# A change to a kernel

A Trainium2 kernel in raw Bass. Each change is traced through the code before it is run; then its result is given, and at the end why.

## The inputs

From the reference program:

~~~python
kernel_name = 'mk_xattn_seq_d2_seqx_r8_d2b663'
~~~

The reference program's inputs, by name, type and shape:

~~~text
x: float32 [32, 128, 128]
ctx_1024: float32 [32, 128, 128]
itok_BxS_0_255: int32 [32, 128]
mask_BxS2_if1: int32 [32, 128]
L0_xattn_Wq: float32 [128, 128]
L0_xattn_bq: float32 [128]
L0_xattn_Wk: float32 [128, 128]
L0_xattn_bk: float32 [128]
L0_xattn_Wv: float32 [128, 128]
L0_xattn_bv: float32 [128]
L0_xattn_Wo: float32 [128, 128]
L0_xattn_bo: float32 [128]
L0_xattn_ln_gamma: float32 [128]
L0_xattn_ln_beta: float32 [128]
L1_xattn_gamma_q: float32 [128]
L1_xattn_gamma_kv: float32 [128]
L1_xattn_Wq: float32 [128, 128]
L1_xattn_Wk: float32 [128, 128]
L1_xattn_Wv: float32 [128, 128]
L1_xattn_Wo: float32 [128, 128]
~~~

## The kernel

This version passes the check below. Parts that the changes do not touch are left out, as marked.

~~~python
from contextlib import ExitStack
import concourse.bass as bass
from concourse import mybir
ALU = mybir.AluOpType
ACT = mybir.ActivationFunctionType
AX = mybir.AxisListType
F32 = mybir.dt.float32
BF16 = mybir.dt.bfloat16
I32 = mybir.dt.int32
LN_EPS = 1e-5
RMS_EPS = 1.1920929e-07
DEN_EPS = 1e-6
MASKED = -1e9
GROUP = 4
UNROLL = 2 * GROUP
TERMS = 6
# ... lines 17 to 19 left out
    def __init__(self, base, it=None):
        self.base, self.it = base, it
        self.s = base % GROUP
    def b(self, lag):
        return Count(self.base + lag, UNROLL, self.it)
    def g(self, lag):
        return Count(self.base // GROUP + lag, UNROLL // GROUP, self.it)
class Count:
    def __init__(self, first, stride, it):
        self.first, self.stride, self.it = first, stride, it
    def within(self, n):
        return 0 <= self.first < n
    def value(self, times=1, plus=0):
        v = self.first * times + plus
        if self.it is None:
            return max(v, 0)
        assert v > 0
        return v + self.it * (self.stride * times)
    def half(self):
        return Count(self.first // 2, self.stride // 2, self.it)
def xattn_kernel(nc, x, xT_in, ctx, cT_in, idx, mask, w_qk, w_rest, cols_in, rows_in, out):
    B, S, D = x.shape
    H = 16
    HD = D // H
    T = H // 2
    NG = B // GROUP
    GT = GROUP * S
    E_ROWS = TERMS * HD
    MASK_ROW = 2 * E_ROWS
    M_ROW = MASK_ROW + 1
    A_ROWS = MASK_ROW + 1
    B_ROWS = M_ROW + 2
# ... lines 52 to 58 stand in the diff
    with es:
        def sb(name, shape, dt=F32):
            return es.enter_context(nc.sbuf_tensor(name, shape, dt))
        def sem(name):
            return es.enter_context(nc.semaphore(name))
        def sems(name, n):
            return [sem(f"{name}{i}") for i in range(n)]
        q_scr = [nc.dram_tensor(f"q_scr{i}", [TERMS, D, GT], BF16).ap() for i in range(2)]
        k_scr = [nc.dram_tensor(f"k_scr{i}", [TERMS, D, GT], BF16).ap() for i in range(2)]
        ident = sb("ident", [P, P])
        wqk = sb("wqk", [P, 2, P])
        wrest = sb("wrest", [P, 6, P])
        woT, wq1T, wo1T = wrest[:, 3, :], wrest[:, 4, :], wrest[:, 5, :]
        cols = sb("cols", [P, 5])
        rows_bc = sb("rows_bc", [P, 3, P])
        ones = sb("ones", [2, GT], BF16)
# ... lines 75 to 78 left out
        eps = sb("eps", [P, GROUP + 2])
        xT = [sb(f"xT{i}", [P, GT]) for i in range(2)]
        cTk = [sb(f"cTk{i}", [P, GT]) for i in range(2)]
# ... lines 82 to 87 left out
        keep = sb("keep", [P, GT])
        mrow = sb("mrow", [1, GT], BF16)
        q3 = sb("q3", [P, 3, GT], BF16)
        k3 = sb("k3", [P, 3, GT], BF16)
        rq = sb("rq", [P, GT])
        kf = sb("kf", [P, GT])
        rk = sb("rk", [P, GT])
        qst = [sb(f"qst{i}", [P, T, 2, GT], BF16) for i in range(2)]
        kst = [sb(f"kst{i}", [P, T, GT], BF16) for i in range(2)]
# ... lines 97 to 102 left out
        negmax = sb("negmax", [P, H])
        m_hi = sb("m_hi", [H, P], BF16)
        m_lo = sb("m_lo", [H, P], BF16)
        probs = [sb(f"probs{i}", [P, CH, 4 * P]) for i in range(2)]
        pvs = sb("pvs", [P, 2, P])
        rden = sb("rden", [P, T, 2])
        on = sb("on", [P, P])
        onT = sb("onT", [P, P])
        xb = [sb(f"xb{i}", [P, P]) for i in range(2)]
        y = sb("y", [P, P])
# ... lines 113 to 119 stand in the diff
        sq_c = sb("sq_c", [P, P])
        sq_x = sb("sq_x", [P, P])
        xssq = sb("xssq", [P, 1])
        floor = sb("floor", [P, 1])
        x1T = sb("x1T", [P, P])
        q1 = sb("q1", [P, P])
        prodk = sb("prodk", [P, 3 * H, HD])
        s48 = sb("s48", [P, 3 * H])
        w48 = sb("w48", [P, 3, H])
        den = sb("den", [P, H])
        denm = sb("denm", [P, H])
        rec = sb("rec", [P, H])
        wn = sb("wn", [P, 3, H])
        prodv = sb("prodv", [P, 3, P])
        o1a = sb("o1a", [P, P])
        o1 = sb("o1", [P, P])
        o1T = sb("o1T", [P, P])
        def bank(name):
            return es.enter_context(nc.psum_tensor(name, [P, 512], F32))
        ps_a = [bank("ps_a0"), bank("ps_a1")]
        ps_b = [bank("ps_b0"), bank("ps_b1")]
        ps_tok = bank("ps_tok")
        ps_prep = bank("ps_prep")
# ... lines 143 to 148 stand in the diff
        idx_in, xres_in = sems("idx_in", 2), sems("xres_in", 2)
        q_ps, q_hi, q_r, q_mid, q_lo = [sem(n) for n in ("q_ps", "q_hi", "q_r", "q_mid", "q_lo")]
        k_ps, k_f, k_hi, k_r, k_mid, k_lo = [sem(n) for n in ("k_ps", "k_f", "k_hi", "k_r", "k_mid", "k_lo")]
        keep_ok, mrow_ok = sem("keep_ok"), sem("mrow_ok")
        q_written, k_written = sem("q_written"), sem("k_written")
        q_stacked, k_stacked = sems("q_stacked", 2), sems("k_stacked", 2)
        cssq_ok, cms_ok, crs_ok = sem("cssq_ok"), sem("cms_ok"), sem("crs_ok")
        onehot_ok, onehot2_ok = sem("onehot_ok"), sem("onehot2_ok")
        vkv_ps, v_ok, kv1_ok = sem("vkv_ps"), sem("v_ok"), sem("kv1_ok")
# ... lines 158 to 165 stand in the diff
            "selk_ps", "prodk_ok", "s48_ok", "w48_ok", "den_ok", "denm_ok", "rec_ok", "wn_ok")]
        selv_ps, prodv_ok, o1_ok, o1T_ps, o1T_ok, wo1_ps, out_ok = [sem(n) for n in (
            "selv_ps", "prodv_ok", "o1_ok", "o1T_ps", "o1T_ok", "wo1_ps", "out_ok")]
        out_stored = sems("out_stored", 2)
        FIRST, LOOP, LAST = -2 * GROUP, UNROLL, B + GROUP
        LOOPS = (B - 2 * GROUP - LOOP) // UNROLL
        def run(eng, step):
            for n in range(FIRST, LOOP):
                step(Step(n))
            with eng.Fori(0, LOOPS) as it:
# ... lines 176 to 186 left out
        def bcast_of(tensor, g):
            at = g.value(GT)
            flat = tensor.rearrange("(a b) s -> a (b s)", a=1)
            part = flat[:, at:at + GT] if g.it is None else flat[:, bass.ds(at, GT)]
            return part.to_broadcast([P, GT])
        block = es.enter_context(nc.Block())
        @block.sync
        def _(sp):
            sp.dma_start(wqk[:, :, :], w_qk).then_inc(wqk_in, 16)
            def write_scratch(scr, parts, runs, repeat, done):
                for i, (t0, n) in enumerate(runs):
                    src = parts[:, i:i + 1, :].to_broadcast([P, n, GT]) if repeat else parts[:, 0:n, :]
# ... lines 199 to 204 stand in the diff
                sp.dma_start(maskb[p][:, :], bcast_of(mask, g)).then_inc(mask_in[p], 16)
            def load_context(g, p):
                sp.dma_start(cg[p][:, :, :], rows_of(ctx, g)).then_inc(c_in[p], 16)
            def step(st):
                s = st.s
                if st.it is None and st.base == FIRST:
                    for g in range(2):
                        load_group(Count(g, 0, None), g)
# ... lines 213 to 218 stand in the diff
                b, g = st.b(1), st.g(1)
                if b.within(B):
                    qs = qst[(b.first // GROUP) % 2]
                    at = (b.first % GROUP) * S
                    for i, (m, ok) in enumerate(((m_hi, m_hi_ok), (m_lo, m_lo_ok))):
                        if i == 1 and s == 0 and g.within(NG):
                            sp.wait_ge(q_written, g.value(48, 48))
                        sp.wait_ge(ok, b.value(plus=1))
                        sp.dma_start(qs[M_ROW + i:M_ROW + i + 1, :, :, at:at + S].rearrange("p t e n -> p (t e) n"),
# ... lines 228 to 241 stand in the diff
                                     head_rows(k_scr[p], e)).then_inc(k_stacked[p], 16)
                    sp.wait_ge(mrow_ok, g.value(plus=1))
                    sp.dma_start(kst[p][MASK_ROW:MASK_ROW + 1, :, :],
                                 mrow[0:1, None, :].to_broadcast([1, T, GT])).then_inc(k_stacked[p], 16)
                    if g.first >= 2 or g.it is not None:
                        sp.wait_ge(vkv_ps, g.value(GROUP, -GROUP))
                    sp.dma_start(cTv[p][:, :], columns_of(cT_in, g)).then_inc(cv_in[p], 16)
                g = st.g(2)
# ... lines 250 to 259 stand in the diff
                    sp.wait_ge(onehot2_ok, g.value(plus=-1))
                    sp.wait_ge(onehot_ok, g.value(plus=-1))
                    sp.dma_start(idxb[p][:, :], bcast_of(idx, g)).then_inc(idx_in[p], 16)
                g = st.g(1)
                if s == 2 and g.within(NG):
                    sp.wait_ge(xb_ok, g.value(GROUP, -GROUP))
                    sp.dma_start(xres[g.first % 2][:, :, :], rows_of(x, g)).then_inc(xres_in[g.first % 2], 16)
                g = st.g(-1)
                if s == 3 and g.within(NG):
                    sp.wait_ge(out_ok, g.value(GROUP, GROUP))
                    sp.dma_start(rows_of(out, g), outg[g.first % 2][:, :, :]).then_inc(out_stored[g.first % 2], 16)
# ... lines 271 to 274 left out
        def _(pool):
            setup = [0]
            def alone(ins):
                ins.then_inc(pool_setup, 1)
                setup[0] += 1
                pool.wait_ge(pool_setup, setup[0])
            pool.memset(ones[:, :], 1.0).then_inc(ones_ok, 1)
            pool.memset(qst[1][0:2 * E_ROWS, :, :, :].rearrange("p t e n -> p (t e n)").bitcast(F32), 0.0).then_inc(qst_zero, 1)
            alone(pool.memset(ident[:, :], 0.0))
            alone(pool.affine_select(out=ident[:, :], in_=ident[:, :], compare_op=ALU.not_equal, fill=1.0,
                                     base=0, pattern=[[-1, P]], channel_multiplier=1))
            alone(pool.iota(pos[:, :], pattern=[[-1, 3]], base=1, channel_multiplier=1,
                            allow_small_or_imprecise_dtypes=True))
            alone(pool.memset(eps[:, 0:GROUP], RMS_EPS))
# ... lines 289 to 294 stand in the diff
                    v = vpad[i][:, :, :].rearrange("p (t e) c -> p t e c", e=2)
                    alone(pool.memset(v[:, :, e, 16 + HD * e:16 + HD * (e + 1)], 1.0))
            pool.sem_inc(vpad_ok, 1)
            def power(dst, base, n, ok):
                return pool.tensor_tensor(dst, base, m_half[:, 0:n], ALU.pow).then_inc(ok, 1)
            def step(st):
                s = st.s
                b = st.b(-2)
                if b.within(B):
                    pool.wait_ge(t1_ok, b.value(plus=1))
                    pool.tensor_tensor(t2[:, :], t1[:, :], rows_bc[:, 1, :], ALU.mult).then_inc(t2_ok, 1)
# ... lines 306 to 318 stand in the diff
                    pool.wait_ge(idx_in[hot_g.first % 2], hot_g.half().value(16, 16))
                    pool.wait_ge(selv_ps, hot_g.value(GROUP, -GROUP))
                b = st.b(0)
                if b.within(B):
                    g = st.g(0)
                    if s == 0:
                        pool.wait_ge(xres_in[g.first % 2], g.half().value(16, 16))
                    if b.first == 0:
# ... lines 327 to 332 stand in the diff
                    if j == 1:
                        hot_j.then_inc(onehot_ok, 1)
                g = st.g(1)
                p = g.first % 2
                if s == 0 and g.within(NG):
                    pool.wait_ge(cssq_ok, g.value(GROUP, GROUP))
                    pool.tensor_tensor(cms[:, :], cssq[p][:, :], eps[:, 0:GROUP], ALU.add).then_inc(cms_ok, 1)
                    pool.wait_ge(cms_ok, g.value(plus=1))
                    pool.wait_ge(kv1_ok, g.value(GROUP, -GROUP))
                    power(crs[p][:, :], cms[:, :], GROUP, crs_ok)
                g = st.g(2)
# ... lines 344 to 370 stand in the diff
            pe.wait_ge(wqk_in, 16)
            def step(st):
                s = st.s
                cur, ahead, after = st.b(0), st.b(2), st.b(-1)
                def scores_kq(c):
# ... lines 376 to 378 left out
                    if c == 0:
                        pe.wait_ge(m_stacked, cur.value(32, 32))
# ... lines 381 to 431 left out
                def to_tokens():
                    if after.within(B):
                        pe.wait_ge(pvs_ok, after.value(plus=1))
                        for half in range(2):
                            last = nc.tensor.transpose(ps_tok[:, P * half:P * (half + 1)], pvs[:, half, :], ident[:, :])
                        last.then_inc(tok_ps, 1)
                def to_features():
                    if after.within(B):
                        pe.wait_ge(on_ok, after.value(plus=1))
                        nc.tensor.transpose(ps_tok[:, 0:P], on[:, :], ident[:, :]).then_inc(onT_ps, 1)
                def out_proj0():
                    if after.within(B):
                        pe.wait_ge(onT_ok, after.value(plus=1))
                        nc.tensor.matmul(ps_tok[:, 0:P], onT[:, :], woT, start=True, stop=True).then_inc(wo_ps, 1)
                def l1_transpose():
# ... lines 447 to 462 stand in the diff
                    if which == 0:
# ... lines 464 to 469 stand in the diff
                    for j in range(3):
                        last = nc.tensor.matmul(ps_sel[:, P * j:P * (j + 1)],
                                                onehot[(b.first // GROUP) % 2][:, j, i * S:(i + 1) * S],
                                                kv1[b.first % 4][:, P * which:P * (which + 1)], start=True, stop=True)
                    last.then_inc(done, 1)
                def l1_out_transpose():
                    b = st.b(-3)
                    if b.within(B):
                        pe.wait_ge(o1_ok, b.value(plus=1))
                        if st.b(-2).within(B):
                            pe.wait_ge(q1_ok, st.b(-2).value(plus=1))
                        else:
                            pe.wait_ge(out_ok, b.value())
                        nc.tensor.transpose(ps_l1[:, 0:P], o1[:, :], ident[:, :]).then_inc(o1T_ps, 1)
# ... lines 484 to 488 left out
                def project_ctx():
                    b = st.b(1)
                    if not b.within(B):
                        return
                    i, p = b.first % GROUP, (b.first // GROUP) % 2
                    gb = Step(st.base - 1, st.it).g(2)
                    if s == 1 and gb.within(NG):
                        pe.wait_ge(q_r, gb.value(plus=1))
                    elif s == 2 and gb.within(NG):
                        pe.wait_ge(k_f, gb.value(plus=1))
                    else:
                        pe.wait_ge(kv1_ok, b.value())
                    if i == 0:
                        gh = Count(b.first // GROUP, UNROLL // GROUP, b.it).half()
                        pe.wait_ge(cv_in[p], gh.value(16, 16))
                    nc.tensor.matmul(ps_prep[:, 0:3 * P], cTv[p][:, i * S:(i + 1) * S],
                                     wrest[:, 0:3, :], start=True, stop=True).then_inc(vkv_ps, 1)
                def group_piece():
                    g = st.g(2)
                    if s > 1 or not g.within(NG):
                        return
# ... lines 510 to 561 stand in the diff
                act.activation(kv, kv, ACT.Copy, scale=cols[:, 4:5])
                act.activation(wq1T, wq1T, ACT.Copy, scale=cols[:, 3:4]).then_inc(wt_ok, 1)
            def step(st):
                s = st.s
                cur = st.b(0)
                g2 = st.g(2)
                def exps(c):
                    if cur.within(B):
                        act.wait_ge(b_ps, cur.value(4, c + 1))
                        if c == 0:
                            act.wait_ge(pv_ps, cur.value(plus=-1))
                        act.activation(probs[cur.first % 2][:, c, :], ps_b[c % 2][:, :], ACT.Exp, scale=SCALE).then_inc(exp_ok, 1)
# ... lines 574 to 587 stand in the diff
                    p, i = gb.first % 2, b.first % GROUP
                    if i == 0:
                        act.wait_ge(c_in[p], gb.half().value(16, 16))
# ... lines 591 to 606 stand in the diff
                        act.wait_ge(vpad_ok, 1)
                    act.wait_ge(vkv_ps, b.value(plus=1))
                    act.wait_ge(pv_ps, b.value(plus=-1))
                    v = vpad[b.first % 2][:, :, :].rearrange("p (t e) c -> p t e c", e=2)
# ... lines 611 to 640 stand in the diff
                    act.wait_ge(crs_ok, gb.value(plus=1))
# ... lines 642 to 651 stand in the diff
                    act.activation(q3[:, 0, :], ps_prep[:, :], ACT.Identity, bias=cols[:, 0:1]).then_inc(q_hi, 1)
            run(act, step)
# ... lines 654 to 660 stand in the diff
                ahead = st.b(2)
# ... lines 662 to 667 stand in the diff
                        dve.wait_ge(a_ps, ahead.value(4, c + 1))
                        if c == 0:
# ... lines 670 to 676 stand in the diff
                    dve.wait_ge(tok_ps, a.value(plus=1))
                    nc.vector.reciprocal(rden[:, :, :], pair[:, :, 16:32:HD]).then_inc(rden_ok, 1)
                    dve.wait_ge(rden_ok, a.value(plus=1))
                    dve.wait_ge(onT_ps, a.value())
                    nc.vector.tensor_tensor(on[:, :].rearrange("p (t e d) -> p t e d", e=2, d=HD),
# ... lines 682 to 687 stand in the diff
                    nc.vector.tensor_scalar(keep[:, :], maskb[g2.first % 2][:, :], 0.0, None, ALU.not_equal).then_inc(keep_ok, 1)
                if s == 2 and g2.within(NG):
# ... lines 690 to 692 left out
                    nc.vector.tensor_scalar(mrow[0:1, :], maskb[g2.first % 2][0:1, :], 0.0, MASKED / SCALE, ALU.is_equal, ALU.mult).then_inc(mrow_ok, 1)
                g = st.g(1)
                if s == 3 and g.within(NG):
                    if g.first == 0:
                        dve.wait_ge(pool_setup, SETUP_OPS)
# ... lines 698 to 712 stand in the diff
                    dve.wait_ge(q1_ok, b.value(plus=1))
                    nc.vector.tensor_tensor(prodk[:, :, :].rearrange("p (j h) d -> p j (h d)", j=3),
# ... lines 715 to 724 stand in the diff
                    dve.wait_ge(wo1_ps, c.value(plus=1))
                    if c.first % GROUP == 0:
# ... lines 727 to 742 stand in the diff
                                                   in1=s48[:, :], op0=ALU.max, op1=ALU.mult).then_inc(w48_ok, 1)
                    dve.wait_ge(w48_ok, b.value(plus=1))
                    nc.vector.tensor_reduce(den[:, :], w48[:, :, :].rearrange("p j h -> p h j"), AX.X, ALU.add).then_inc(den_ok, 1)
                max_low()
                if b.within(B):
                    dve.wait_ge(den_ok, b.value(plus=1))
                    dve.wait_ge(floor_ok, b.value(plus=1))
# ... lines 750 to 778 stand in the diff
_ROWS = ('L0_xattn_bo', 'L0_xattn_ln_gamma', 'L0_xattn_ln_beta')
def kernel(**inputs):
# ... lines 781 to 786 left out
    shape, D = x.shape, x.shape[-1]
# ... lines 788 to 811 left out
~~~

## The check

Each version is built for the chip and then run in the instruction-level simulator with its race detector on. The run must end, and the outputs must be finite and agree with the reference within bounds. A version can fail by a data race, a semaphore race, a deadlock, NaN or inf, wrong values, a read of memory that it has not written, or a refusal by the build. The simulator fills memory that was never written with NaN and refuses most reads of bytes that still belong to an earlier tile. The race detector takes semaphore waits and drains, with what follows from them, as order. Queue order serves between TensorE's matmuls and transposes, except in the row-tile case below; on another engine it does not order a compute instruction's write after an earlier compute instruction's read, whatever the distance. It also counts as data races, when nothing orders them, two engines on one PSUM bank and 32-partition quadrant, reads included; two matmuls from different row tiles of one tiling mode into one bank and quadrant; and two Pool instructions in which different Q7 cores both read or both write the same 16 partitions, the cores being counted from each operand's start partition. A wait on an engine's compute instruction covers its earlier compute instructions. Most reads of SBUF or PSUM bytes last written under another tensor's name are refused, padding included.

## Change 1, to the kernel above

~~~diff
--- before.py
+++ after.py
@@ -52,7 +52,7 @@
     CH = 4
     SCALE = float(HD) ** -0.5
     FLOOR_SCALE = DEN_EPS * HD
-    SETUP_OPS = 13
+    SETUP_OPS = 14
     P = 128
     assert S == P and D == P and NG >= 8 and NG % 2 == 0
     es = ExitStack()
@@ -113,7 +113,10 @@
         bn = sb("bn", [P, 6])
         mv = sb("mv", [P, 2])
         ve = sb("ve", [P, 1])
+        nmu = sb("nmu", [P, 1])
         rstd = sb("rstd", [P, 1])
+        nmr = sb("nmr", [P, 1])
+        zero = sb("zero", [P, 1])
         t1 = sb("t1", [P, P])
         t2 = sb("t2", [P, P])
         x1 = [sb(f"x1_{i}", [P, P]) for i in range(4)]
@@ -143,6 +146,7 @@
         ps_l1 = bank("ps_l1")
         ps_sel = bank("ps_sel")
         wqk_in, wrest_in, vec_in, ones_in = sem("wqk_in"), sem("wrest_in"), sem("vec_in"), sem("ones_in")
+        rows_ok = sem("rows_ok")
         pool_setup, ones_ok, qst_zero, vpad_ok = sem("pool_setup"), sem("ones_ok"), sem("qst_zero"), sem("vpad_ok")
         wt_ok, bv_ok, c0_ps, c0_ok = sem("wt_ok"), sem("bv_ok"), sem("c0_ps"), sem("c0_ok")
         x_in, ck_in, cv_in, c_in, mask_in = [sems(n, 2) for n in ("x_in", "ck_in", "cv_in", "c_in", "mask_in")]
@@ -158,8 +162,8 @@
         a_ps, a_max, mT_ps, m_hi_ok, m_lo_ok, m_stacked = [sem(n) for n in ("a_ps", "a_max", "mT_ps", "m_hi_ok", "m_lo_ok", "m_stacked")]
         b_ps, exp_ok, pv_ps, pvs_ok = sem("b_ps"), sem("exp_ok"), sem("pv_ps"), sem("pvs_ok")
         tok_ps, rden_ok, on_ok, onT_ps, onT_ok, wo_ps = [sem(n) for n in ("tok_ps", "rden_ok", "on_ok", "onT_ps", "onT_ok", "wo_ps")]
-        xb_ok, y_ok, bn_ok, mv_ok, ve_ok, rstd_ok, t1_ok, t2_ok, x1_ok = [sem(n) for n in (
-            "xb_ok", "y_ok", "bn_ok", "mv_ok", "ve_ok", "rstd_ok", "t1_ok", "t2_ok", "x1_ok")]
+        xb_ok, y_ok, bn_ok, mv_ok, ve_ok, nmu_ok, rstd_ok, nmr_ok, t1_ok, t2_ok, x1_ok = [sem(n) for n in (
+            "xb_ok", "y_ok", "bn_ok", "mv_ok", "ve_ok", "nmu_ok", "rstd_ok", "nmr_ok", "t1_ok", "t2_ok", "x1_ok")]
         xssq_ok, floor_ok, o1a_ok = sem("xssq_ok"), sem("floor_ok"), sem("o1a_ok")
         x1T_ps, x1T_ok, q1_ps, q1_ok = sem("x1T_ps"), sem("x1T_ok"), sem("q1_ps"), sem("q1_ok")
         selk_ps, prodk_ok, s48_ok, w48_ok, den_ok, denm_ok, rec_ok, wn_ok = [sem(n) for n in (
@@ -199,6 +203,10 @@
                     sp.dma_start(scr[t0:t0 + n].rearrange("t r n -> r t n"), src).then_inc(done, 16)
             def head_rows(scr, e):
                 return scr[:, HD * T * e:HD * T * (e + 1), :].rearrange("t (d a) n -> t d (a n)", a=T)
+            def stack_q(p):
+                for e in range(2):
+                    sp.dma_start(qst[p][E_ROWS * e:E_ROWS * (e + 1), :, e, :],
+                                 head_rows(q_scr[p], e)).then_inc(q_stacked[p], 16)
             def load_group(g, p):
                 sp.dma_start(xT[p][:, :], columns_of(xT_in, g)).then_inc(x_in[p], 16)
                 sp.dma_start(cTk[p][:, :], columns_of(cT_in, g)).then_inc(ck_in[p], 16)
@@ -213,6 +221,14 @@
                     sp.dma_start(wrest[:, :, :], w_rest).then_inc(wrest_in, 16)
                     for g in range(2):
                         load_context(Count(g, 0, None), g)
+                    sp.wait_ge(ones_ok, 1)
+                    for i in range(2):
+                        sp.dma_start(qst[i][MASK_ROW:MASK_ROW + 1, :, :, :].rearrange("p t e n -> p (t e) n"),
+                                     ones[0:1, None, :].to_broadcast([1, 2 * T, GT])).then_inc(ones_in, 16)
+                        sp.dma_start(kst[i][M_ROW:M_ROW + 2, :, :],
+                                     ones[0:2, None, :].to_broadcast([2, T, GT])).then_inc(ones_in, 16)
+                    sp.dma_start(rows_bc[:, :, :].rearrange("p a n -> p (a n)"),
+                                 rows_in.rearrange("(b a) n -> b (a n)", b=1).to_broadcast([P, 3 * P])).then_inc(rows_ok, 16)
                 g = st.g(2)
                 if s == 0 and g.first >= 2 and g.within(NG):
                     load_group(g, g.first % 2)
@@ -228,14 +244,9 @@
                                      m[:, :]).then_inc(m_stacked, 16)
                 p = g.first % 2
                 if s == 0 and g.within(NG):
-                    if not b.within(B):
-                        sp.wait_ge(q_written, g.value(48, 48))
-                    if st.it is None:
-                        sp.wait_ge(qst_zero, 2)
                     sp.wait_ge(b_ps, g.value(4 * GROUP, -4 * GROUP))
-                    for e in range(2):
-                        sp.dma_start(qst[p][E_ROWS * e:E_ROWS * (e + 1), :, e, :],
-                                     head_rows(q_scr[p], e)).then_inc(q_stacked[p], 16)
+                    if st.it is not None or g.first > 0:
+                        stack_q(p)
                     sp.wait_ge(k_written, g.value(48, 48))
                     for e in range(2):
                         sp.dma_start(kst[p][E_ROWS * e:E_ROWS * (e + 1), :, :].rearrange("p t n -> p (t n)"),
@@ -250,10 +261,14 @@
                 if s == 0 and g.first >= 2 and g.within(NG):
                     load_context(g, g.first % 2)
                 p = g.first % 2
+                if st.it is None and st.base == FIRST + 2:
+                    sp.wait_ge(q_written, 48)
+                    sp.wait_ge(qst_zero, 2)
+                    stack_q(p)
                 if s == 1 and g.within(NG):
                     sp.wait_ge(q_lo, g.value(plus=1))
                     write_scratch(q_scr[p], q3, Q_RUNS, True, q_written)
-                if s == 2 and g.within(NG):
+                if s == 3 and g.within(NG):
                     sp.wait_ge(k_lo, g.value(plus=1))
                     write_scratch(k_scr[p], k3, K_RUNS, False, k_written)
                 if s == 3 and g.within(NG):
@@ -289,6 +304,7 @@
             alone(pool.memset(eps[:, GROUP:GROUP + 1], FLOOR_SCALE * RMS_EPS))
             alone(pool.memset(eps[:, GROUP + 1:GROUP + 2], LN_EPS))
             alone(pool.memset(m_half[:, :], -0.5))
+            alone(pool.memset(zero[:, :], 0.0))
             for i in range(2):
                 alone(pool.memset(vpad[i][:, :, :], 0.0))
                 for e in range(2):
@@ -306,13 +322,6 @@
                     pool.wait_ge(t2_ok, b.value(plus=1))
                     pool.wait_ge(out_ok, b.value(plus=-3))
                     pool.tensor_tensor(x1[b.first % 4][:, :], t2[:, :], rows_bc[:, 2, :], ALU.add).then_inc(x1_ok, 1)
-                b = st.b(-3)
-                if b.within(B):
-                    pool.wait_ge(prodv_ok, b.value(plus=1))
-                    pool.tensor_tensor(o1a[:, :], prodv[:, 0, :], prodv[:, 1, :], ALU.add).then_inc(o1a_ok, 1)
-                    pool.wait_ge(o1a_ok, b.value(plus=1))
-                    pool.wait_ge(o1T_ps, b.value())
-                    pool.tensor_tensor(o1[:, :], o1a[:, :], prodv[:, 2, :], ALU.add).then_inc(o1_ok, 1)
                 hot_g = st.g(1) if s == 3 else st.g(0)
                 hot = s in (3, 0) and hot_g.within(NG)
                 if s == 3 and hot:
@@ -327,6 +336,13 @@
                         pool.wait_ge(c0_ok, 1)
                     pool.wait_ge(y_ok, b.value(plus=-1))
                     pool.tensor_tensor(xb[b.first % 2][:, :], xres[g.first % 2][:, s, :], c0[:, :], ALU.add).then_inc(xb_ok, 1)
+                b = st.b(-3)
+                if b.within(B):
+                    pool.wait_ge(prodv_ok, b.value(plus=1))
+                    pool.tensor_tensor(o1a[:, :], prodv[:, 0, :], prodv[:, 1, :], ALU.add).then_inc(o1a_ok, 1)
+                    pool.wait_ge(o1a_ok, b.value(plus=1))
+                    pool.wait_ge(o1T_ps, b.value())
+                    pool.tensor_tensor(o1[:, :], o1a[:, :], prodv[:, 2, :], ALU.add).then_inc(o1_ok, 1)
                 if hot:
                     p, j = hot_g.first % 2, (0 if s == 3 else 1)
                     hot_j = pool.tensor_scalar(onehot[p][:, j, :], idxb[p][:, :], pos[:, j:j + 1], None, ALU.is_equal)
@@ -344,27 +360,31 @@
                 if s == 1 and g.within(NG):
                     pool.wait_ge(q_mid, g.value(plus=1))
                     pool.tensor_tensor(q3[:, 2, :], rq[:, :], q3[:, 1, :], ALU.subtract).then_inc(q_lo, 1)
+                if s == 3 and g.within(NG):
+                    pool.wait_ge(k_mid, g.value(plus=1))
+                    pool.tensor_tensor(k3[:, 2, :], rk[:, :], k3[:, 1, :], ALU.subtract).then_inc(k_lo, 1)
+                b = st.b(-2)
+                if b.within(B):
+                    pool.wait_ge(xssq_ok, b.value(plus=1))
+                    pool.wait_ge(denm_ok, b.value())
+                    pool.tensor_tensor(floor[:, :], xssq[:, :], eps[:, GROUP:GROUP + 1], ALU.add).then_inc(floor_ok, 1)
+                b = st.b(-1)
+                if b.within(B):
+                    pool.wait_ge(mv_ok, b.value(plus=1))
+                    pool.tensor_tensor(ve[:, :], mv[:, 1:2], eps[:, GROUP + 1:GROUP + 2], ALU.add).then_inc(ve_ok, 1)
+                    pool.wait_ge(nmr_ok, b.value())
+                    pool.tensor_tensor(nmu[:, :], zero[:, :], mv[:, 0:1], ALU.subtract).then_inc(nmu_ok, 1)
+                    pool.wait_ge(ve_ok, b.value(plus=1))
+                    pool.wait_ge(t1_ok, b.value())
+                    power(rstd[:, :], ve[:, :], 1, rstd_ok)
+                    pool.wait_ge(nmu_ok, b.value(plus=1))
+                    pool.wait_ge(rstd_ok, b.value(plus=1))
+                    pool.tensor_tensor(nmr[:, :], nmu[:, :], rstd[:, :], ALU.mult).then_inc(nmr_ok, 1)
+                g = st.g(2)
                 if s == 2 and g.within(NG):
                     pool.wait_ge(k_hi, g.value(plus=1))
                     pool.wait_ge(k_mid, g.value())
                     pool.tensor_tensor(rk[:, :], kf[:, :], k3[:, 0, :], ALU.subtract).then_inc(k_r, 1)
-                b = st.b(-2)
-                if b.within(B):
-                    pool.wait_ge(xssq_ok, b.value(plus=1))
-                    pool.wait_ge(denm_ok, b.value())
-                    pool.tensor_tensor(floor[:, :], xssq[:, :], eps[:, GROUP:GROUP + 1], ALU.add).then_inc(floor_ok, 1)
-                b = st.b(-1)
-                if b.within(B):
-                    pool.wait_ge(mv_ok, b.value(plus=1))
-                    pool.tensor_tensor(ve[:, :], mv[:, 1:2], eps[:, GROUP + 1:GROUP + 2], ALU.add).then_inc(ve_ok, 1)
-                if b.within(B):
-                    pool.wait_ge(ve_ok, b.value(plus=1))
-                    pool.wait_ge(t1_ok, b.value())
-                    power(rstd[:, :], ve[:, :], 1, rstd_ok)
-                g = st.g(2)
-                if s == 2 and g.within(NG):
-                    pool.wait_ge(k_mid, g.value(plus=1))
-                    pool.tensor_tensor(k3[:, 2, :], rk[:, :], k3[:, 1, :], ALU.subtract).then_inc(k_lo, 1)
             run(pool, step)
         @block.tensor
         def _(pe):
@@ -447,16 +467,15 @@
                     b = st.b(-2)
                     if b.within(B):
                         pe.wait_ge(x1_ok, b.value(plus=1))
-                        pe.wait_ge(prodv_ok, b.value())
-                        nc.tensor.transpose(ps_sel[:, 3 * P:4 * P], x1[b.first % 4][:, :], ident[:, :]).then_inc(x1T_ps, 1)
+                        pe.wait_ge(out_ok, b.value(plus=-1))
+                        nc.tensor.transpose(ps_l1[:, 0:P], x1[b.first % 4][:, :], ident[:, :]).then_inc(x1T_ps, 1)
                 def l1_query():
                     b = st.b(-2)
                     if b.within(B):
                         pe.wait_ge(x1T_ok, b.value(plus=1))
-                        pe.wait_ge(out_ok, b.value(plus=-1))
                         nc.tensor.matmul(ps_l1[:, 0:P], x1T[:, :], wq1T, start=True, stop=True).then_inc(q1_ps, 1)
                 def select(which, done):
-                    b = st.b(-2)
+                    b = st.b(-2 - which)
                     if not b.within(B):
                         return
                     i = b.first % GROUP
@@ -464,6 +483,7 @@
                         if i == 0:
                             pe.wait_ge(onehot_ok, st.g(0).value(plus=1))
                             pe.wait_ge(onehot2_ok, st.g(0).value(plus=1))
+                        pe.wait_ge(prodv_ok, b.value())
                         pe.wait_ge(kv1_ok, b.value(plus=1))
                     else:
                         pe.wait_ge(prodk_ok, b.value(plus=1))
@@ -510,52 +530,46 @@
                     p = g.first % 2
                     if st.b(1).within(B):
                         pe.wait_ge(kv1_ok, st.b(1).value(plus=1))
+                    early = st.it is None and st.base < 0
+                    k_bank = ps_l1 if early else ps_prep
                     if s == 0:
                         pe.wait_ge(x_in[p], g.half().value(16, 16))
-                        pe.wait_ge(k_f, g.value())
+                        pe.wait_ge(q_r, g.value())
                         nc.tensor.matmul(ps_prep[:, :], wqk[:, 0, :], xT[p][:, :], start=True, stop=True).then_inc(q_ps, 1)
                     else:
                         pe.wait_ge(ck_in[p], g.half().value(16, 16))
-                        pe.wait_ge(q_r, g.value(plus=1))
-                        nc.tensor.matmul(ps_prep[:, :], wqk[:, 1, :], cTk[p][:, :], start=True, stop=True).then_inc(k_ps, 1)
+                        pe.wait_ge(k_f, g.value())
+                        nc.tensor.matmul(k_bank[:, :], wqk[:, 1, :], cTk[p][:, :], start=True, stop=True).then_inc(k_ps, 1)
                 if st.it is None and st.base == -1:
                     pe.wait_ge(bv_ok, 1)
                     nc.tensor.matmul(ps_tok[:, 0:P], bv_rep[:, :], woT, start=True, stop=True).then_inc(c0_ps, 1)
                 scores_kq(0)
                 scores_qk(0)
+                select(1, selv_ps)
+                to_tokens()
                 scores_kq(1)
-                to_tokens()
                 scores_qk(1)
                 l1_transpose()
+                to_features()
                 scores_kq(2)
                 scores_qk(2)
-                project_ctx()
-                to_features()
+                select(0, selk_ps)
                 l1_query()
                 scores_kq(3)
                 scores_qk(3)
+                l1_out_transpose()
                 out_proj0()
-                l1_out_transpose()
-                select(0, selk_ps)
+                project_ctx()
                 l1_out_proj()
                 max_rows()
                 values()
                 group_piece()
-                select(1, selv_ps)
             run(pe, step)
         @block.scalar
         def _(act):
             with nc.allow_non_contiguous_dma("five numbers a partition, once"):
                 act.dma_start(cols[:, :], cols_in).then_inc(vec_in, 16)
-            act.dma_start(rows_bc[:, :, :].rearrange("p a n -> p (a n)"),
-                          rows_in.rearrange("(b a) n -> b (a n)", b=1).to_broadcast([P, 3 * P])).then_inc(vec_in, 16)
-            act.wait_ge(ones_ok, 1)
-            for i in range(2):
-                act.dma_start(qst[i][MASK_ROW:MASK_ROW + 1, :, :, :].rearrange("p t e n -> p (t e) n"),
-                              ones[0:1, None, :].to_broadcast([1, 2 * T, GT])).then_inc(ones_in, 16)
-                act.dma_start(kst[i][M_ROW:M_ROW + 2, :, :],
-                              ones[0:2, None, :].to_broadcast([2, T, GT])).then_inc(ones_in, 16)
-            act.wait_ge(vec_in, 32)
+            act.wait_ge(vec_in, 16)
             def scale_weights():
                 act.wait_ge(wrest_in, 16)
                 kv = wrest[:, 1:3, :].rearrange("p a n -> p (a n)")
@@ -574,14 +588,40 @@
                 if st.it is None and st.base == FIRST + 3:
                     scale_weights()
                 exps(0)
+                if s == 3 and g2.within(NG):
+                    act.wait_ge(k_r, g2.value(plus=1))
+                    act.activation(k3[:, 1, :], rk[:, :], ACT.Copy).then_inc(k_mid, 1)
+                exps(1)
+                b = st.b(-2)
+                if b.within(B):
+                    act.wait_ge(x1T_ps, b.value(plus=1))
+                    act.wait_ge(q1_ps, b.value())
+                    act.activation(x1T[:, :], ps_l1[:, 0:P], ACT.Copy).then_inc(x1T_ok, 1)
+                b = st.b(-1)
+                if b.within(B):
+                    act.wait_ge(onT_ps, b.value(plus=1))
+                    act.wait_ge(wo_ps, b.value())
+                    act.activation(onT[:, :], ps_tok[:, 0:P], ACT.Copy).then_inc(onT_ok, 1)
+                exps(2)
+                b = st.b(-2)
+                if b.within(B):
+                    act.wait_ge(x1_ok, b.value(plus=1))
+                    act.wait_ge(floor_ok, b.value())
+                    act.wait_ge(xssq_ok, b.value())
+                    act.activation(sq_x[:, :], x1[b.first % 4][:, :], ACT.Square, scale=(FLOOR_SCALE / D) ** 0.5, accum_out=xssq[:, :]).then_inc(xssq_ok, 1)
                 if s == 1 and g2.within(NG):
                     act.wait_ge(q_r, g2.value(plus=1))
                     act.activation(q3[:, 1, :], rq[:, :], ACT.Copy).then_inc(q_mid, 1)
+                b = st.b(-2)
+                if b.within(B):
+                    act.wait_ge(q1_ps, b.value(plus=1))
+                    act.wait_ge(prodk_ok, b.value())
+                    act.activation(q1[:, :], ps_l1[:, 0:P], ACT.Copy).then_inc(q1_ok, 1)
+                exps(3)
                 if s == 2 and g2.within(NG):
                     act.wait_ge(k_f, g2.value(plus=1))
                     act.wait_ge(k_written, g2.value(48))
                     act.activation(k3[:, 0, :], kf[:, :], ACT.Copy).then_inc(k_hi, 1)
-                exps(1)
                 b = st.b(2 * GROUP - 1)
                 if b.within(B):
                     gb = Count(b.first // GROUP, UNROLL // GROUP, b.it)
@@ -591,16 +631,11 @@
                         act.wait_ge(cms_ok, gb.value(plus=-1))
                     act.wait_ge(cssq_ok, b.value())
                     act.activation(sq_c[:, :], cg[p][:, i, :], ACT.Square, scale=float(D) ** -0.5, accum_out=cssq[p][:, i:i + 1]).then_inc(cssq_ok, 1)
-                b = st.b(-2)
-                if b.within(B):
-                    act.wait_ge(x1T_ps, b.value(plus=1))
-                    act.wait_ge(q1_ps, b.value())
-                    act.activation(x1T[:, :], ps_sel[:, 3 * P:4 * P], ACT.Copy).then_inc(x1T_ok, 1)
-                    act.wait_ge(x1_ok, b.value(plus=1))
-                    act.wait_ge(floor_ok, b.value())
-                    act.wait_ge(xssq_ok, b.value())
-                    act.activation(sq_x[:, :], x1[b.first % 4][:, :], ACT.Square, scale=(FLOOR_SCALE / D) ** 0.5, accum_out=xssq[:, :]).then_inc(xssq_ok, 1)
-                exps(2)
+                b = st.b(-3)
+                if b.within(B):
+                    act.wait_ge(o1T_ps, b.value(plus=1))
+                    act.wait_ge(wo1_ps, b.value())
+                    act.activation(o1T[:, :], ps_l1[:, 0:P], ACT.Copy).then_inc(o1T_ok, 1)
                 b = st.b(1)
                 if b.within(B):
                     if b.it is None and b.first == 0:
@@ -611,30 +646,6 @@
                     src = ps_prep[:, 0:P].rearrange("p (t e d) -> p t e d", e=2, d=HD)
                     act.activation(v[:, :, 0, 0:HD], src[:, :, 0, :], ACT.Copy)
                     act.activation(v[:, :, 1, HD:2 * HD], src[:, :, 1, :], ACT.Copy).then_inc(v_ok, 1)
-                b = st.b(-1)
-                if b.within(B):
-                    act.wait_ge(onT_ps, b.value(plus=1))
-                    act.wait_ge(wo_ps, b.value())
-                    act.activation(onT[:, :], ps_tok[:, 0:P], ACT.Copy).then_inc(onT_ok, 1)
-                b = st.b(-2)
-                if b.within(B):
-                    act.wait_ge(q1_ps, b.value(plus=1))
-                    act.wait_ge(prodk_ok, b.value())
-                    act.activation(q1[:, :], ps_l1[:, 0:P], ACT.Copy).then_inc(q1_ok, 1)
-                if s == 2 and g2.within(NG):
-                    act.wait_ge(k_r, g2.value(plus=1))
-                    act.activation(k3[:, 1, :], rk[:, :], ACT.Copy).then_inc(k_mid, 1)
-                exps(3)
-                b = st.b(-3)
-                if b.within(B):
-                    act.wait_ge(o1T_ps, b.value(plus=1))
-                    act.wait_ge(wo1_ps, b.value())
-                    act.activation(o1T[:, :], ps_l1[:, 0:P], ACT.Copy).then_inc(o1T_ok, 1)
-                b = st.b(2)
-                if b.within(B):
-                    act.wait_ge(mT_ps, b.value(plus=1))
-                    act.wait_ge(m_stacked, b.value(32))
-                    act.activation(m_hi[:, :], ps_a[0][0:H, 0:P], ACT.Copy).then_inc(m_hi_ok, 1)
                 b = st.b(1)
                 if b.within(B):
                     gb = Count(b.first // GROUP, UNROLL // GROUP, b.it)
@@ -642,10 +653,21 @@
                     act.wait_ge(selv_ps, b.value(plus=-3))
                     act.activation(kv1[b.first % 4][:, :], ps_prep[:, P:3 * P], ACT.Copy,
                                    scale=crs[gb.first % 2][:, b.first % GROUP:b.first % GROUP + 1]).then_inc(kv1_ok, 1)
+                b = st.b(2)
+                if b.within(B):
+                    act.wait_ge(mT_ps, b.value(plus=1))
+                    act.wait_ge(m_stacked, b.value(32))
+                    act.activation(m_hi[:, :], ps_a[0][0:H, 0:P], ACT.Copy).then_inc(m_hi_ok, 1)
                 if cur.within(B):
                     act.wait_ge(pv_ps, cur.value(plus=1))
                     act.wait_ge(tok_ps, cur.value())
                     act.activation(pvs[:, :, :].rearrange("p a n -> p (a n)"), ps_tok[:, 0:2 * P], ACT.Copy).then_inc(pvs_ok, 1)
+                b = st.b(-1)
+                if b.within(B):
+                    act.wait_ge(rstd_ok, b.value(plus=1))
+                    act.wait_ge(nmr_ok, b.value(plus=1))
+                    act.wait_ge(t2_ok, b.value())
+                    act.activation(t1[:, :], y[:, :], ACT.Identity, bias=nmr[:, :], scale=rstd[:, :]).then_inc(t1_ok, 1)
                 if s == 0 and g2.within(NG):
                     act.wait_ge(q_ps, g2.value(plus=1))
                     act.wait_ge(q_written, g2.value(48))
@@ -654,7 +676,7 @@
         @block.vector
         def _(dve):
             nc.vector.memset(qst[0][0:2 * E_ROWS, :, :, :].rearrange("p t e n -> p (t e n)").bitcast(F32), 0.0).then_inc(qst_zero, 1)
-            dve.wait_ge(vec_in, 16 * 2)
+            dve.wait_ge(vec_in, 16)
             nc.vector.tensor_copy(bv_rep[:, :], cols[:, 2:3].to_broadcast([P, P])).then_inc(bv_ok, 1)
             def step(st):
                 s = st.s
@@ -662,6 +684,7 @@
                 g2 = st.g(2)
                 if st.it is None and st.base == -1:
                     dve.wait_ge(c0_ps, 1)
+                    dve.wait_ge(rows_ok, 16)
                     nc.vector.tensor_tensor(c0[:, :], ps_tok[:, 0:P], rows_bc[:, 0, :], ALU.add).then_inc(c0_ok, 1)
                 def maxima(c):
                     if ahead.within(B):
@@ -670,7 +693,21 @@
                             dve.wait_ge(mT_ps, ahead.value())
                         nc.vector.tensor_reduce(negmax[:, 4 * c:4 * c + 4], ps_a[c % 2][:, :].rearrange("p (h k) -> p h k", h=4),
                                                 AX.X, ALU.max, negate=True).then_inc(a_max, 1)
+                def max_low():
+                    if ahead.within(B):
+                        dve.wait_ge(m_hi_ok, ahead.value(plus=1))
+                        dve.wait_ge(m_stacked, ahead.value(32))
+                        nc.vector.tensor_tensor(m_lo[:, :], ps_a[0][0:H, 0:P], m_hi[:, :], ALU.subtract).then_inc(m_lo_ok, 1)
                 maxima(0)
+                c = st.b(-3)
+                if c.within(B):
+                    dve.wait_ge(wn_ok, c.value(plus=1))
+                    dve.wait_ge(selv_ps, c.value(plus=1))
+                    dve.wait_ge(o1_ok, c.value())
+                    nc.vector.tensor_tensor(prodv[:, :, :].rearrange("p j (h d) -> p (j h) d", d=HD),
+                                            ps_sel[:, 0:3 * P].rearrange("p (c d) -> p c d", d=HD),
+                                            wn[:, :, :].rearrange("p j h -> p (j h)")[:, :, None].to_broadcast([P, 3 * H, HD]),
+                                            ALU.mult).then_inc(prodv_ok, 1)
                 a = st.b(-1)
                 if a.within(B):
                     pair = ps_tok[:, 0:2 * P].rearrange("p (t c) -> p t c", c=32)
@@ -682,6 +719,18 @@
                                             pair[:, :, 0:16].rearrange("p t (e d) -> p t e d", d=HD),
                                             rden[:, :, :, None].to_broadcast([P, T, 2, HD]), ALU.mult).then_inc(on_ok, 1)
                 maxima(1)
+                if s == 1 and g2.within(NG):
+                    dve.wait_ge(q_hi, g2.value(plus=1))
+                    dve.wait_ge(q_lo, g2.value())
+                    nc.vector.scalar_tensor_tensor(out=rq[:, :], in0=ps_prep[:, :], scalar=cols[:, 0:1],
+                                                   in1=q3[:, 0, :], op0=ALU.add, op1=ALU.subtract).then_inc(q_r, 1)
+                if s == 2 and g2.within(NG):
+                    dve.wait_ge(k_ps, g2.value(plus=1))
+                    dve.wait_ge(keep_ok, g2.value(plus=1))
+                    dve.wait_ge(k_r, g2.value())
+                    k_bank = ps_l1 if st.it is None and st.base < 0 else ps_prep
+                    nc.vector.scalar_tensor_tensor(out=kf[:, :], in0=k_bank[:, :], scalar=cols[:, 1:2],
+                                                   in1=keep[:, :], op0=ALU.add, op1=ALU.mult).then_inc(k_f, 1)
                 maxima(2)
                 if s == 1 and g2.within(NG):
                     dve.wait_ge(mask_in[g2.first % 2], g2.half().value(16, 16))
@@ -698,15 +747,6 @@
                     dve.wait_ge(idx_in[g.first % 2], g.half().value(16, 16))
                     dve.wait_ge(selv_ps, g.value(GROUP, -GROUP))
                     nc.vector.tensor_scalar(onehot[g.first % 2][:, 2, :], idxb[g.first % 2][:, :], pos[:, 2:3], None, ALU.is_equal).then_inc(onehot2_ok, 1)
-                maxima(3)
-                if a.within(B):
-                    dve.wait_ge(wo_ps, a.value(plus=1))
-                    dve.wait_ge(xb_ok, a.value(plus=1))
-                    nc.vector.tensor_tensor(y[:, :], ps_tok[:, 0:P], xb[a.first % 2][:, :], ALU.add).then_inc(y_ok, 1)
-                    dve.wait_ge(y_ok, a.value(plus=1))
-                    nc.vector.bn_stats(bn[:, :], y[:, :]).then_inc(bn_ok, 1)
-                    dve.wait_ge(bn_ok, a.value(plus=1))
-                    dve.wait_ge(ve_ok, a.value())
                 b = st.b(-2)
                 if b.within(B):
                     dve.wait_ge(selk_ps, b.value(plus=1))
@@ -715,10 +755,21 @@
                                             ps_sel[:, 0:3 * P].rearrange("p (j n) -> p j n", j=3),
                                             q1[:, None, :].to_broadcast([P, 3, P]), ALU.mult).then_inc(prodk_ok, 1)
                 if a.within(B):
-                    nc.vector.bn_aggr(mv[:, :], bn[:, :]).then_inc(mv_ok, 1)
+                    dve.wait_ge(wo_ps, a.value(plus=1))
+                    dve.wait_ge(xb_ok, a.value(plus=1))
+                    dve.wait_ge(t1_ok, a.value())
+                    nc.vector.tensor_tensor(y[:, :], ps_tok[:, 0:P], xb[a.first % 2][:, :], ALU.add).then_inc(y_ok, 1)
+                maxima(3)
+                if a.within(B):
+                    dve.wait_ge(y_ok, a.value(plus=1))
+                    nc.vector.bn_stats(bn[:, :], y[:, :]).then_inc(bn_ok, 1)
+                    dve.wait_ge(bn_ok, a.value(plus=1))
+                    dve.wait_ge(nmu_ok, a.value())
                 if b.within(B):
                     dve.wait_ge(prodk_ok, b.value(plus=1))
                     nc.vector.tensor_reduce(s48[:, :], prodk[:, :, :], AX.X, ALU.add).then_inc(s48_ok, 1)
+                if a.within(B):
+                    nc.vector.bn_aggr(mv[:, :], bn[:, :]).then_inc(mv_ok, 1)
                 c = st.b(-3)
                 if c.within(B):
                     gc = Count(c.first // GROUP, UNROLL // GROUP, c.it)
@@ -727,16 +778,6 @@
                         dve.wait_ge(out_stored[gc.first % 2], gc.half().value(16))
                     nc.vector.tensor_tensor(outg[gc.first % 2][:, c.first % GROUP, :], ps_l1[:, 0:P],
                                             x1[c.first % 4][:, :], ALU.add).then_inc(out_ok, 1)
-                def max_low():
-                    if ahead.within(B):
-                        dve.wait_ge(m_hi_ok, ahead.value(plus=1))
-                        dve.wait_ge(m_stacked, ahead.value(32))
-                        nc.vector.tensor_tensor(m_lo[:, :], ps_a[0][0:H, 0:P], m_hi[:, :], ALU.subtract).then_inc(m_lo_ok, 1)
-                def standardize():
-                    if a.within(B):
-                        dve.wait_ge(rstd_ok, a.value(plus=1))
-                        dve.wait_ge(t2_ok, a.value())
-                        nc.vector.tensor_scalar(t1[:, :], y[:, :], mv[:, 0:1], rstd[:, :], ALU.subtract, ALU.mult).then_inc(t1_ok, 1)
                 if b.within(B):
                     dve.wait_ge(s48_ok, b.value(plus=1))
                     nc.vector.scalar_tensor_tensor(out=w48[:, :, :].rearrange("p j h -> p (j h)"), in0=s48[:, :], scalar=0.0,
@@ -750,29 +791,8 @@
                     nc.vector.tensor_scalar(denm[:, :], den[:, :], floor[:, :], None, ALU.max).then_inc(denm_ok, 1)
                     dve.wait_ge(denm_ok, b.value(plus=1))
                     nc.vector.reciprocal(rec[:, :], denm[:, :]).then_inc(rec_ok, 1)
-                standardize()
-                if b.within(B):
                     dve.wait_ge(rec_ok, b.value(plus=1))
                     nc.vector.tensor_tensor(wn[:, :, :], w48[:, :, :], rec[:, None, :].to_broadcast([P, 3, H]), ALU.mult).then_inc(wn_ok, 1)
-                if b.within(B):
-                    dve.wait_ge(wn_ok, b.value(plus=1))
-                    dve.wait_ge(selv_ps, b.value(plus=1))
-                    dve.wait_ge(o1_ok, b.value())
-                    nc.vector.tensor_tensor(prodv[:, :, :].rearrange("p j (h d) -> p (j h) d", d=HD),
-                                            ps_sel[:, 0:3 * P].rearrange("p (c d) -> p c d", d=HD),
-                                            wn[:, :, :].rearrange("p j h -> p (j h)")[:, :, None].to_broadcast([P, 3 * H, HD]),
-                                            ALU.mult).then_inc(prodv_ok, 1)
-                if s == 0 and g2.within(NG):
-                    dve.wait_ge(q_hi, g2.value(plus=1))
-                    dve.wait_ge(q_lo, g2.value())
-                    nc.vector.scalar_tensor_tensor(out=rq[:, :], in0=ps_prep[:, :], scalar=cols[:, 0:1],
-                                                   in1=q3[:, 0, :], op0=ALU.add, op1=ALU.subtract).then_inc(q_r, 1)
-                if s == 1 and g2.within(NG):
-                    dve.wait_ge(k_ps, g2.value(plus=1))
-                    dve.wait_ge(keep_ok, g2.value(plus=1))
-                    dve.wait_ge(k_r, g2.value())
-                    nc.vector.scalar_tensor_tensor(out=kf[:, :], in0=ps_prep[:, :], scalar=cols[:, 1:2],
-                                                   in1=keep[:, :], op0=ALU.add, op1=ALU.mult).then_inc(k_f, 1)
             run(dve, step)
 _WEIGHTS = ('L0_xattn_Wv', 'L1_xattn_Wk', 'L1_xattn_Wv', 'L0_xattn_Wo', 'L1_xattn_Wq', 'L1_xattn_Wo')
 _COLS = ('L0_xattn_bv', 'L1_xattn_gamma_q', 'L1_xattn_gamma_kv')
~~~

### Trace

1. The diff in order.
- `SETUP_OPS` goes 13 to 14. There are new [P,1] tiles `nmu`, `nmr`, `zero` and new semaphores `rows_ok`, `nmu_ok`, `nmr_ok`.
- SP: `stack_q` is factored out. The ones and `rows_bc` DMAs move from ACT to SP. Group 0's stack moves to base -6, and two of its waits move or go. The `k_scr` write goes from s==2 to s==3.
- Pool: memset of `zero`; `o1` after `xb`; `k_lo` at s==3; `k_r` last; new `nmu` and `nmr`.
- PE: x1 transpose from `ps_sel` to `ps_l1`; `select(1)` at lag -3; early k in `ps_l1`; changed waits; new order.
- ACT: reordered, gains `t1`, `vec_in` 16.
- DVE: `prodv` at lag -3 first, `q_r` at s==1, `k_f` at s==2, `y` before `maxima(3)`, `standardize` gone.

2. Setup counts. `alone` runs for ident (2), iota, three eps, `m_half`, `zero` = 8, then vpad 2*(1+2) = 6, giving 14. `vec_in` now has one DMA, and 16 is its full count. `ones_in` still receives four DMAs (64). `sp.wait_ge(ones_ok, 1)` precedes them.

3. Is `rows_bc` read before it lands? DVE's c0 add waits `rows_ok` 16. Pool's first t2 is at base 2, after it waited `c0_ok` at base 0, so it is covered through DVE.

4. Group 0 stack. At base -6, `st.g(2)` is 0, so p=0. SP waits `q_written` 48, the full count of base -7's three runs, and `qst_zero` 2. Base -4 skips (g.first 0), so `q_stacked[0]` gets 32 once. Base 0 has g=1: its `q_written` wait used to sit in the stack block only when b was not within. Here b(1)=1 is within, so the i==1 path waits 96. In the loop the same path serves. For the last group base is B-8 and b(1) is within.

5. `ps_prep`. Base -8: q0. Base -4: q1 waits `q_r` 1, and `q_r` waits `q_hi`, so both readers are done. k0 and k1 (bases -7, -3) go to `ps_l1`; the second waits `k_f` 1. DVE reads them at bases -6 and -2, and both tests `base < 0` agree. Base 1's k goes to `ps_prep`, and base 2 reads `ps_prep`.
   Does base -1's `project_ctx` overwrite q1 before DVE's read? s is 3 and `kv1_ok` is 0, so no wait there. DVE's `q_r` (base -3) precedes base -2's maxima. PE's max rows need all of those maxima at base -2; that wait is in lines left out, but the bank's reuse by chunk 2 needs one as well. The explicit part is not visible; the old `k_f` of base -3 stood in the same position.

6. The removed `q_r` wait before the k matmul: in steady state at n=9 (s=1), `project_ctx` waits `gb` with Step(8).g(2)=4, `q_r` 5. The matmul then follows `kv1_ok` of b(1). At n=10 it waits `k_f` 5. `ps_prep` therefore goes q, projection, k, projection, each after its readers.

7. `ps_l1` at step n: x1 transpose waits `out_ok` n-3, which includes out(n-4), the last reader. The query waits `x1T_ok`, the o1 transpose waits `q1_ok` n-1, the output projection needs o1T. At base B+2, b(-2) is outside and `out_ok` B-1 stands in. At base 2 the early k1 was read at base -2, ahead of DVE maxima that PE has consumed.

8. `ps_sel`: `select(1)` for n-3 waits `prodk_ok` n-2. `select(0)` for n-2 waits `prodv_ok` n-2, so prodv(n-3) has finished. `kv1[(n+1)%4]` is the slot `select(1)` of n-3 reads; ACT waits `selv_ps` with plus=-3, i.e. n-2, which includes it. Onehot for group g waits `selv_ps` 4g-4, the last batch of g-2, reached at step 4g-2, one step before the write.

9. `wn` on DVE: prodv(n-3) reads it at the start of step n, and wn(n-2) is written at the end, with no direct wait. Queue order does not serve. DVE's prodk wait on `selk_ps` n-1 follows PE's `prodv_ok` n-2, so the read is over. `w48`: wn(n-3) was waited on through `wn_ok` in the prodv block.

10. Normalisation. `y` write waits `t1_ok` n-1 (ACT read of n-2) and `bn_ok` was waited earlier. `bn` overwrite: that `t1_ok` follows `nmr`, which follows `mv_ok`, so bn_aggr has ended. `mv` overwrite waits `nmu_ok`, which covers the earlier ve read. `nmu` overwrite waits `nmr_ok`; `nmr` and `rstd` overwrite wait `t1_ok`; `ve` overwrite follows the previous `rstd_ok` wait. `t1` overwrite waits `t2_ok`. Algebra: y*rstd + (-mu)*rstd equals (y-mu)*rstd. Bias and scale are [P,1] SBUF pointers, which the Trainium skill's ScalarE page allows.

11. `keep` is written with only `mask_in` waited. Is k_f(g-1)'s read over? At base -3, DVE first waits `q_hi` 2. ACT issues that after its base -6 `k_hi`, which waited `k_f` 1. It closes; in steady state PE's `k_f` wait adds the same order.

12. `k3`/`rk`: `k_hi`(g) waits `k_written` 48g, which SP issues after `k_lo`(g-1). That orders Pool's earlier read of rk before the new `k_r`. `kf` overwrite waits `k_r`, itself behind `k_hi`. `load_group` at s==0 follows SP's waits on `k_lo` and `mrow_ok`, so xT, cTk and maskb are free. Scratch rewrites follow PE's use of the stacked copy.
    `o1a`: Pool's `prodv_ok` wait follows DVE's `o1_ok` wait, so the earlier o1 read is over.

13. Deadlock, step n. PE: chunk 0, `select(1)` (prodk from n-1), tokens. DVE: maxima(0), prodv, on, maxima(1). PE: x1 transpose (x1 from Pool's start), features, chunk 2, `select(0)`. ACT: x1T, onT after exps(1), then xssq, q1. PE: query, chunk 3, o1 transpose. Pool reaches o1 after xb(n), needing y(n-2). DVE: prodk, y (t1 from n-1), maxima(3), mv. Pool: floor, nmr; then ACT's t1 last. At s==0 Pool's cms waits ACT's sq_c, which needs x1 (already issued) and the prior floor. At s==2 `k_r` waits `k_hi`; ACT's `k_mid` is one step later. At s==3 SP waits `k_lo` after its m DMAs for n+1. The stack at 4j-4 follows the `k_scr` write at 4j-5, and PE needs it at 4j-2. No cycle appears.
    In-loop values stay positive at base 8: `b(-3)` 5, x1's `out_ok` 3.

14. Weighing: no fault found. The riskiest new accesses are prodv's late read of `wn`, closed by `pe.wait_ge(prodv_ok, b.value())` through `selk_ps`, and base -1's projection over q1, which leans partly on unprinted waits. The forecast is a pass.

Verdict before the run: it passes the check (chance of passing: 87 in 100).

### Result

The version passed the check.

## Why change 1 passed

A near version deadlocked:

~~~text
DeadlockException: Deadlock detected!
simulate(): machine quiescent with 6 timeline(s) still parked — deadlock:
  Core 0: ACT waits for PL, PL waits for ACT.
  The program has branches, so an instruction said to be still to come may never run.
  Core 0: ACT is stuck at I-3485 (Activation, kernel.py:623): k_r (Sem135) is 0 and must be >= 1. PL I-463 (TensorTensor, kernel.py:387) would add 1, but comes 1 instruction after I-462, where PL is stuck; 5 more instructions would add to it.
[cut]
~~~

From that version to this one:

~~~diff
--- before.py
+++ after.py
@@ -592,5 +592,4 @@
                     act.wait_ge(k_r, g2.value(plus=1))
                     act.activation(k3[:, 1, :], rk[:, :], ACT.Copy).then_inc(k_mid, 1)
-                exps(3)
                 exps(1)
                 b = st.b(-2)
@@ -619,7 +618,4 @@
                     act.wait_ge(prodk_ok, b.value())
                     act.activation(q1[:, :], ps_l1[:, 0:P], ACT.Copy).then_inc(q1_ok, 1)
-                if s == 2 and g2.within(NG):
-                    act.wait_ge(k_r, g2.value(plus=1))
-                    act.activation(k3[:, 1, :], rk[:, :], ACT.Copy).then_inc(k_mid, 1)
                 exps(3)
                 if s == 2 and g2.within(NG):
~~~

The k split is the place that could most easily have locked. It runs ACT to Pool to ACT: `k_hi` from `kf`, then `k_r`, then `k_mid`. Here ACT issues `k_hi` at s==2, after `exps(3)`. Pool, last in that step, has `pool.wait_ge(k_hi, g.value(plus=1))` and then raises `k_r`. ACT reads `rk` only under `if s == 3 and g2.within(NG):`, one step later, so its wait comes behind the `k_hi` that Pool needs.

The near version also kept the old s==2 block with `act.wait_ge(k_r, g2.value(plus=1))` ahead of `exps(3)`, and so ahead of the `k_hi` activation. At base -6, g2 is 0. ACT waits for `k_r` 1 while Pool needs `k_hi` 1, which is further down ACT's own queue.

The message fits: `k_r (Sem135) is 0 and must be >= 1`, and I-463, which would add 1, comes one instruction after the stuck I-462. That I-462 is the `k_hi` wait is likely, since its operand is not printed; the other printed wait there, `k_mid` at 0, is already met.

The rule comes from the code and the message: an in-order queue cannot pass a wait whose supplier needs a later instruction of that same queue.

On a chip. No chip run of this version is shown, and a pass in the simulator leaves that open.

The trace in hindsight. The forecast was right. Step 13 decided it: "At s==2 `k_r` waits `k_hi`; ACT's `k_mid` is one step later" is the order whose violation deadlocked the near version. It gives the closing order in one clause, without walking ACT's s==2 queue. Recounted: 14 setup increments, `ones_in` 64, `q_written` 96 at base 0, `q_r` 5 and `k_f` 5 at steps 9 and 10, `selv_ps` 4g-4 reached at step 4g-2.

Step 5 rested on left-out lines for the order between DVE's read of group 1's q in `ps_prep` and the projection at base -1. The pass settles that doubt for the checker only. Steps 7 and 13 also lean partly on PE waits that are not printed.

To carry over. When a block is moved later in an engine's queue, check that the old copy is gone. For a chain that leaves the engine and returns, check that each returning wait stands after the instruction that feeds the other engine, starting with the first prologue trip.
